# GNN kernel: layer-2 edge statistics of both chunks share one buffer and one short vector chain, and the order of dense and edge work is set per phase

A Trainium2 kernel in raw Bass, reviewed for correctness before it was run.

## The reference

~~~python
import numpy as np
import jax
import jax.numpy as jnp
def _softmax(x, axis=-1):
    return jax.nn.softmax(x, axis=axis)
def _gelu(x):
    return jax.nn.gelu(x, approximate=True)
def _silu(x):
    return jax.nn.silu(x)
def _sigmoid(x):
    return jax.nn.sigmoid(x)
def _layernorm(x, axis=-1, eps=1e-05):
    m = jnp.mean(x, axis=axis, keepdims=True)
    v = jnp.var(x, axis=axis, keepdims=True)
    return (x - m) / jnp.sqrt(v + eps)
def _scatter_add(tgt, idx, src, axis=0):
    return tgt.at[idx].add(src)
def _segment_sum(src, seg, n):
    return jax.ops.segment_sum(src, seg, n)
kernel_name = 'mk_gnn_resnorm_d4_gnn_r64_822c5d'
def setup_inputs(seed: int=0):
    np.random.seed(seed)
    _w = jnp.asarray
    def _rec_inputs():
        import jax
        import jax.numpy as jnp
        _gk = jax.random.key(seed)
        x = -0.0005121 + 1.001 * jax.random.normal(jax.random.fold_in(_gk, 1), (100000, 64), jnp.float32)
        src = jax.random.randint(jax.random.fold_in(_gk, 2), (25000,), 0, 100000, jnp.int32)
        dst = jnp.minimum((100000 * jax.random.uniform(jax.random.fold_in(_gk, 3), (25000,)) ** 2.0).astype(jnp.int32), 99999)
        _o = jnp.argsort(dst, stable=True)
        src = src[_o]
        dst = dst[_o]
        edge_attr_32 = 0.000216709 + 1.00012 * jax.random.normal(jax.random.fold_in(_gk, 12), (25000, 32), jnp.float32)
        return (x, src, dst, edge_attr_32)
    x, src, dst, edge_attr_32 = _rec_inputs()
    def _L0_gnn_setup():
        import jax, jax.numpy as jnp
        import numpy as np
        N_NODES = 50000
        N_EDGES = 12500
        D_NODE = 64
        D_EDGE = 32
        D_HID = 128
        def _mlp(x, W1, b1, W2, b2):
            return jax.nn.relu(x @ W1 + b1) @ W2 + b2
        key = jax.random.key(seed)
        ks = jax.random.split(key, 12)
        inp = {'nodes': jax.random.normal(ks[0], (N_NODES, D_NODE), dtype=jnp.float32), 'row': jax.random.randint(ks[1], (N_EDGES,), 0, N_NODES, dtype=jnp.int32), 'col': jax.random.randint(ks[2], (N_EDGES,), 0, N_NODES, dtype=jnp.int32), 'edge_features': jax.random.normal(ks[3], (N_EDGES, D_EDGE), dtype=jnp.float32)}
        d_in_msg = 2 * D_NODE + D_EDGE
        inp['mW1'] = jax.random.normal(ks[4], (d_in_msg, D_HID), dtype=jnp.float32) / np.sqrt(d_in_msg)
        inp['mb1'] = jnp.zeros((D_HID,), dtype=jnp.float32)
        inp['mW2'] = jax.random.normal(ks[5], (D_HID, D_NODE), dtype=jnp.float32) / np.sqrt(D_HID)
        inp['mb2'] = jnp.zeros((D_NODE,), dtype=jnp.float32)
        d_in_upd = 2 * D_NODE
        inp['uW1'] = jax.random.normal(ks[6], (d_in_upd, D_HID), dtype=jnp.float32) / np.sqrt(d_in_upd)
        inp['ub1'] = jnp.zeros((D_HID,), dtype=jnp.float32)
        inp['uW2'] = jax.random.normal(ks[7], (D_HID, D_NODE), dtype=jnp.float32) / np.sqrt(D_HID)
        inp['ub2'] = jnp.zeros((D_NODE,), dtype=jnp.float32)
        return inp
    _L0_gnn_all = _L0_gnn_setup()
    _L0_gnn_in = {k: v for k, v in _L0_gnn_all.items() if k in ('mW1', 'mb1', 'mW2', 'mb2', 'uW1', 'ub1', 'uW2', 'ub2')}
    del _L0_gnn_all
    def _L1_gnn_setup():
        import jax, jax.numpy as jnp
        import numpy as np
        N_NODES = 100000
        N_EDGES = 15625
        IN_DIM = 64
        OUT_DIM = 64
        key = jax.random.key(seed)
        k1, k2, k3, k4, k5 = jax.random.split(key, 5)
        feat = jax.random.normal(k1, (N_NODES, IN_DIM), dtype=jnp.float32)
        src = jax.random.randint(k2, (N_EDGES,), 0, N_NODES, dtype=jnp.int32)
        dst = jax.random.randint(k3, (N_EDGES,), 0, N_NODES, dtype=jnp.int32)
        W = 0.1 * jax.random.normal(k4, (OUT_DIM, IN_DIM), dtype=jnp.float32)
        b = jax.random.normal(k5, (OUT_DIM,), dtype=jnp.float32) * (1.0 / np.sqrt(IN_DIM))
        return {'feat': feat, 'src': src, 'dst': dst, 'W': W, 'b': b}
    _L1_gnn_all = _L1_gnn_setup()
    _L1_gnn_in = {k: v for k, v in _L1_gnn_all.items() if k in ('W', 'b')}
    del _L1_gnn_all
    def _L2_gnn_setup():
        import jax, jax.numpy as jnp
        import numpy as np
        N, E, F = (100000, 25000, 64)
        EPS = 1e-05
        key = jax.random.key(seed)
        k1, k2, k3 = jax.random.split(key, 3)
        h = jax.random.normal(k1, (N, F), dtype=jnp.float32)
        src = jax.random.randint(k2, (E,), 0, N, dtype=jnp.int64)
        dst = jax.random.randint(k3, (E,), 0, N, dtype=jnp.int64)
        gamma = jnp.ones((F,), dtype=jnp.float32)
        beta = jnp.zeros((F,), dtype=jnp.float32)
        return {'h': h, 'src': src, 'dst': dst, 'gamma': gamma, 'beta': beta}
    _L2_gnn_all = _L2_gnn_setup()
    _L2_gnn_in = {k: v for k, v in _L2_gnn_all.items() if k in ('gamma', 'beta')}
    del _L2_gnn_all
    def _L3_gnn_setup():
        import jax, jax.numpy as jnp
        import numpy as np
        N_NODES = 50000
        N_EDGES = 12500
        D_IN = 64
        D_OUT = 64
        key = jax.random.key(seed)
        k1, k2, k3, k4 = jax.random.split(key, 4)
        x = jax.random.normal(k1, (N_NODES, D_IN), dtype=jnp.float32)
        edge_index = jax.random.randint(k2, (2, N_EDGES), 0, N_NODES, dtype=jnp.int64)
        W_edge = jax.random.normal(k3, (2 * D_IN, D_OUT), dtype=jnp.float32) * (1.0 / np.sqrt(2 * D_IN))
        b_edge = jnp.zeros((D_OUT,), dtype=jnp.float32)
        W_res = jax.random.normal(k4, (D_IN, D_OUT), dtype=jnp.float32) * (1.0 / np.sqrt(D_IN))
        b_res = jnp.zeros((D_OUT,), dtype=jnp.float32)
        return {'x': x, 'edge_index': edge_index, 'W_edge': W_edge, 'b_edge': b_edge, 'W_res': W_res, 'b_res': b_res}
    _L3_gnn_all = _L3_gnn_setup()
    _L3_gnn_in = {k: v for k, v in _L3_gnn_all.items() if k in ('W_edge', 'b_edge', 'W_res', 'b_res')}
    del _L3_gnn_all
    return {'x': x, 'src': src, 'dst': dst, 'edge_attr_32': edge_attr_32, 'L0_gnn_mW1': _L0_gnn_in['mW1'], 'L0_gnn_mb1': _L0_gnn_in['mb1'], 'L0_gnn_mW2': _L0_gnn_in['mW2'], 'L0_gnn_mb2': _L0_gnn_in['mb2'], 'L0_gnn_uW1': _L0_gnn_in['uW1'], 'L0_gnn_ub1': _L0_gnn_in['ub1'], 'L0_gnn_uW2': _L0_gnn_in['uW2'], 'L0_gnn_ub2': _L0_gnn_in['ub2'], 'L1_gnn_W': _L1_gnn_in['W'], 'L1_gnn_b': _L1_gnn_in['b'], 'L2_gnn_gamma': _L2_gnn_in['gamma'], 'L2_gnn_beta': _L2_gnn_in['beta'], 'L3_gnn_W_edge': _L3_gnn_in['W_edge'], 'L3_gnn_b_edge': _L3_gnn_in['b_edge'], 'L3_gnn_W_res': _L3_gnn_in['W_res'], 'L3_gnn_b_res': _L3_gnn_in['b_res']}
def reference(x, src, dst, edge_attr_32, L0_gnn_mW1, L0_gnn_mb1, L0_gnn_mW2, L0_gnn_mb2, L0_gnn_uW1, L0_gnn_ub1, L0_gnn_uW2, L0_gnn_ub2, L1_gnn_W, L1_gnn_b, L2_gnn_gamma, L2_gnn_beta, L3_gnn_W_edge, L3_gnn_b_edge, L3_gnn_W_res, L3_gnn_b_res):
    import jax
    import jax.numpy as jnp
    def _L0_gnn_ref(nodes, row, col, edge_features, mW1, mb1, mW2, mb2, uW1, ub1, uW2, ub2):
        import jax, jax.numpy as jnp
        import numpy as np
        N_NODES = 50000
        N_EDGES = 12500
        D_NODE = 64
        D_EDGE = 32
        D_HID = 128
        def _mlp(x, W1, b1, W2, b2):
            return jax.nn.relu(x @ W1 + b1) @ W2 + b2
        msg_in = jnp.concatenate([nodes[row], nodes[col], edge_features], axis=-1)
        messages = _mlp(msg_in, mW1, mb1, mW2, mb2)
        aggregated = jax.ops.segment_sum(messages, col, num_segments=nodes.shape[0])
        upd_in = jnp.concatenate([nodes, aggregated], axis=-1)
        return _mlp(upd_in, uW1, ub1, uW2, ub2)
    def _L1_gnn_ref(feat, src, dst, W, b):
        import jax, jax.numpy as jnp
        import numpy as np
        N_NODES = 100000
        N_EDGES = 15625
        IN_DIM = 64
        OUT_DIM = 64
        msgs = feat[src]
        agg = jax.ops.segment_sum(msgs, dst, num_segments=feat.shape[0])
        return jnp.einsum('nd,od->no', agg, W) + b
    def _L2_gnn_ref(h, src, dst, gamma, beta):
        import jax, jax.numpy as jnp
        import numpy as np
        N, E, F = (100000, 25000, 64)
        EPS = 1e-05
        n_nodes, n_feat = h.shape
        one = jnp.ones_like(src, dtype=h.dtype)
        deg = jax.ops.segment_sum(one, dst, num_segments=n_nodes)
        src_h = h[src]
        s1 = h.sum(-1) + jax.ops.segment_sum(src_h.sum(-1), dst, num_segments=n_nodes)
        s2 = (h * h).sum(-1) + jax.ops.segment_sum((src_h * src_h).sum(-1), dst, num_segments=n_nodes)
        n_elem = (deg + 1.0) * n_feat
        mean = s1 / n_elem
        var = (s2 - n_elem * mean * mean) / (n_elem - 1.0)
        std = jnp.sqrt(jnp.clip(var, 0.0))
        has_msg = deg > 0
        mean = jnp.where(has_msg, mean, 0.0)
        std = jnp.where(has_msg, std, 0.0)
        norm_h = (h - mean[:, None]) / (std[:, None] + EPS)
        return gamma * norm_h + beta
    def _L3_gnn_ref(x, edge_index, W_edge, b_edge, W_res, b_res):
        import jax, jax.numpy as jnp
        import numpy as np
        N_NODES = 50000
        N_EDGES = 12500
        D_IN = 64
        D_OUT = 64
        src, dst = (edge_index[0], edge_index[1])
        x_i = x[dst]
        x_j = x[src]
        msg_in = jnp.concatenate([x_i, x_j - x_i], axis=-1)
        msg = jax.nn.relu(msg_in @ W_edge + b_edge)
        agg = jax.ops.segment_max(msg, dst, num_segments=x.shape[0])
        agg = jnp.where(jnp.isfinite(agg), agg, 0.0)
        return agg + x @ W_res + b_res
    edge_index = jnp.stack([src, dst])
    x = _layernorm(x + _L0_gnn_ref(x, src, dst, edge_attr_32, L0_gnn_mW1, L0_gnn_mb1, L0_gnn_mW2, L0_gnn_mb2, L0_gnn_uW1, L0_gnn_ub1, L0_gnn_uW2, L0_gnn_ub2), axis=-1)
    x = _layernorm(x + _L1_gnn_ref(x, src, dst, L1_gnn_W, L1_gnn_b), axis=-1)
    x = _layernorm(x + _L2_gnn_ref(x, src, dst, L2_gnn_gamma, L2_gnn_beta), axis=-1)
    x = _layernorm(x + _L3_gnn_ref(x, edge_index, L3_gnn_W_edge, L3_gnn_b_edge, L3_gnn_W_res, L3_gnn_b_res), axis=-1)
    return x
_drawn_inputs = setup_inputs
def setup_inputs(seed=0):
    import zlib
    import numpy as np
    out = dict(_drawn_inputs(seed))
    spreads = {'L0_gnn_mb1': (0.0, 0.749),
     'L0_gnn_mb2': (0.0, 0.482),
     'L0_gnn_ub1': (0.0, 0.1),
     'L0_gnn_ub2': (0.0, 0.1),
     'L2_gnn_gamma': (1.0, 0.2),
     'L2_gnn_beta': (0.0, 0.351),
     'L3_gnn_b_edge': (0.0, 0.474),
     'L3_gnn_b_res': (0.0, 0.1)}
    factors = {}
    for name, (base, spread) in spreads.items():
        noise = np.random.default_rng([zlib.crc32(name.encode()), seed]).standard_normal(out[name].shape)
        drawn = base * np.exp(spread * noise) if base else spread * noise
        out[name] = jnp.asarray(drawn.astype(out[name].dtype))
    for name, factor in factors.items():
        out[name] = (out[name] * factor).astype(out[name].dtype)
    return out
~~~

## The kernel before

This version passed the check below.

Parts that the change does not touch are left out, as marked.

~~~python
def build_gnn(nc, x, src, dst, edge_attr, mW1, mb1, mW2, mb2, uW1, ub1, uW2, ub2,
              W1, b1, gamma, beta, W_edge, b_edge, W_res, b_res, out):
    import concourse.bass as bass
    from concourse import mybir
    from contextlib import ExitStack
    f32 = mybir.dt.float32
    i32 = mybir.dt.int32
    ALU = mybir.AluOpType
    ACT = mybir.ActivationFunctionType
    AX = mybir.AxisListType
    N, D = x.shape
    E, DE = edge_attr.shape
    HID = mW1.shape[1]
    P = 125
    D2 = 2 * D
    CT = 4
    CE = CT * P
    NT = E // P
    STEPS = E // (2 * CE)
    R = 8
    BLOCKS = N // (P * R)
    HALF = NT // 2
    PA = 112
    EPS = 1e-5
    STD_EPS_INV = 1.0 / EPS
    FAR = 1048576.0
    N_WORKED = 12
    N_PLAIN = 11
    STAT_STEPS = 9
    LOW = -3.0e38
    assert BLOCKS == 4 * STEPS and NT == 2 * HALF and D2 == 128 and HID == 128
    tables = [nc.dram_tensor(f"edge_rows_{l}", (E, D2), f32, kind="Internal").ap() for l in range(3)]
    src_sorted = nc.dram_tensor("src_sorted", (E, 1), i32, kind="Internal").ap()
    dst_sorted = nc.dram_tensor("dst_sorted", (E, 1), i32, kind="Internal").ap()
    attr_sorted = nc.dram_tensor("attr_sorted", (E, DE), f32, kind="Internal").ap()
    slot_table = nc.dram_tensor("slot_table", (N, 1), f32, kind="Internal").ap()
    same_row = nc.dram_tensor("same_row", (1, E), f32, kind="Internal").ap()
    forget_row = nc.dram_tensor("forget_row", (1, E), f32, kind="Internal").ap()
    gather_view = [t.rearrange("e (k d) -> (e k) d", k=2) for t in tables]
    ctx = ExitStack()
    with ctx:
        def sb(name, shape, dt=f32):
            return ctx.enter_context(nc.sbuf_tensor(name, shape, dt))
        def sem(name):
            return ctx.enter_context(nc.semaphore(name))
        ident = sb("ident", [128, 128])
        ones_row = sb("ones_row", [1, CE])
        ones_col = sb("ones_col", [128, 1])
        ones2 = sb("ones2", [128, 2])
        center2 = sb("center2", [128, 128])
        w_upd_top = sb("w_upd_top", [128, 128])
        w_upd_bot = sb("w_upd_bot", [128, 128])
        w_upd_agg = sb("w_upd_agg", [128, 128])
# ... lines 54 to 93 left out
        slot_fill = sb("slot_fill", [P, NT])
        inv_n = sb("inv_n", [P, NT])
        inv_n1 = sb("inv_n1", [P, NT])
        disorder = sb("disorder", [HALF, 2, P])
        disorder_sum = sb("disorder_sum", [HALF, 1])
        disorder_i = sb("disorder_i", [1, 1], i32)
        SW = E // 20
# ... lines 101 to 122 left out
        d_inv = [sb(f"d_inv{l}", [P, R]) for l in range(4)]
        def two(name, shape, dt=f32):
            return [sb(f"{name}{c}", shape, dt) for c in range(2)]
        e_idx = two("e_idx", [P, 3 * CT], i32)
        e_val = two("e_val", [P, CT])
        e_slot = two("e_slot", [P, CT])
        e_rows = two("e_rows", [P, CT, D2])
        e_src = two("e_src", [P, CT, D2])
        e_attr = two("e_attr", [P, CT, DE])
        e_mask = two("e_mask", [128, CE])
        e_rowsT = two("e_rowsT", [128, CE])
        e_srcT = two("e_srcT", [128, CE])
        e_hid = two("e_hid", [128, CE])
        e_hidS = two("e_hidS", [128, CE])
        e_msg = two("e_msg", [D, CE])
        e_agg = two("e_agg", [128, CE])
        e_deg = two("e_deg", [1, CE])
        e_u = two("e_u", [P, 2 * CT, D])
        e_sq = two("e_sq", [P, 2 * CT, D])
        e_own = two("e_own", [P, CT, D])
        e_new = two("e_new", [P, 2 * CT, D])
        e_var = two("e_var", [P, 2 * CT])
        e_std = two("e_std", [P, 2 * CT])
        e_inv = two("e_inv", [P, 2 * CT])
        e_small = two("e_small", [P, 8, CT])
        bank = [ctx.enter_context(nc.psum_tensor(f"bank{i}", [128, 512], f32)) for i in range(8)]
        d_bank = bank[0:4]
        e_bank = [bank[4:6], bank[6:8]]
        k_zero = sem("k_zero")
        k_ident = sem("k_ident")
        ld_w = sem("ld_w")
        ld_p = sem("ld_p")
        ld_i = sem("ld_i")
        ld_o = sem("ld_o")
        copied = sem("copied")
        falls = sem("falls")
        falls_sum = sem("falls_sum")
        order_known = sem("order_known")
        in_order = sem("in_order")
        sort_in = sem("sort_in")
        sort_out = sem("sort_out")
        k_dve = sem("k_dve")
        k_flags = sem("k_flags")
        k_tr = sem("k_tr")
        k_idx = sem("k_idx")
        k_ready = sem("k_ready")
        flags_out = sem("flags_out")
        slots_clear = sem("slots_clear")
        out_done = sem("out_done")
        def pair(name):
            return [sem(f"{name}_{c}") for c in range(2)]
        slots_set = pair("slots_set")
        slot_idx = pair("slot_idx")
        slot_got = pair("slot_got")
        slot_kept = pair("slot_kept")
        src_known = sem("src_known")
        count_flag = pair("count_flag")
        count_scan = pair("count_scan")
        count_col = pair("count_col")
        count_kept = pair("count_kept")
        d_load, d_hm, d_relu, d_store = [
            sem(f"dense_{n}") for n in ("loaded", "hidden", "relu", "stored")]
        d_tr, d_ev, d_mm, d_us, d_sqs, d_vs, d_sd, d_iv, d_xs = [
            [sem(f"dense_{n}{l}") if l != 1 or n not in ("transposed", "evacuated", "product") else None for l in range(4)]
            for n in ("transposed", "evacuated", "product", "biased", "squared", "summed", "std", "inverse", "normed")]
        class Layer:
            pass
        L = [Layer() for _ in range(4)]
# ... lines 191 to 193 left out
        tr = pair("tr")
        scanned = pair("scanned")
        rowsT = pair("rowsT")
        prod = pair("prod")
        biased = pair("biased")
        sq = pair("sq")
        summed = pair("summed")
        std = pair("std")
        inv = pair("inv")
        new = pair("new")
        for l, y in enumerate(L):
            y.n0 = l * STEPS
            y.r0 = STEPS if l == 3 else 0
            y.s0 = (l - 1) * STEPS
        got_x = pair("got_x")
        got = pair("got")
        stored = pair("stored")
        scattered = pair("scattered")
        attr = pair("attr")
        attr_T = pair("attr_T")
        msg_hid = pair("msg_hid"); msg_relu = pair("msg_relu")
        msg_out = pair("msg_out"); msg_sb = pair("msg_sb")
        upd_hid = pair("upd_hid"); upd_relu = pair("upd_relu")
        src_sq = pair("src_sq"); own_sq = pair("own_sq")
        sums = pair("sums"); stat = pair("stat"); raw_std = pair("raw_std"); var_ok = pair("var_ok")
        scaled = pair("scaled"); scaled_tr = pair("scaled_tr"); scaled_T = pair("scaled_T")
        last_idx = pair("last_idx")
        srcT3 = pair("srcT3"); vz = pair("vz"); z_in = pair("z_in"); z_relu = pair("z_relu")
        block = ctx.enter_context(nc.Block())
        def in_turn(*chains):
            live = list(chains)
            while live:
                for chain in list(live):
                    if next(chain, "end") == "end":
                        live.remove(chain)
        base = {0: 1, "slots": STEPS + 1, 1: 2 * STEPS + 2, 2: 3 * STEPS + 3}
        def phases(eng, dense, layers, slots, after_slots=None):
            def dense_at(n):
                return [dense[l](n - l) for l in (3, 2, 1, 0) if not isinstance(n, int) or 0 <= n - l < BLOCKS]
            def run(first, peeled, step, last=0):
                for t in range(peeled):
                    step(first, t)
                with eng.Fori(peeled, STEPS - last) as t:
                    step(first, t)
                for t in range(STEPS - last, STEPS):
                    step(first, t)
            def layer_step(l):
                def step(first, t):
                    edges = [layers[l](t, c) for c in range(2)]
                    if l < 2:
                        in_turn(*dense_at(first + t), *edges)
                    elif l == 2:
                        in_turn(*edges, *dense_at(first + t))
                    else:
                        in_turn(*edges)
                return step
            def slots_step(first, t):
                in_turn(*dense_at(first + t), slots(t, 0), slots(t, 1))
            in_turn(*dense_at(0))
            run(base[0], 2, layer_step(0))
            run(base["slots"], 1, slots_step)
            if after_slots is not None:
                after_slots()
            in_turn(*dense_at(base[1] - 1))
            run(base[1], 1, layer_step(1))
            in_turn(*dense_at(base[2] - 1))
            run(base[2], 1, layer_step(2), last=3)
            run(0, 1, layer_step(3))
        def again(eng, s, per, t):
            if not isinstance(t, int) or t > 0:
                eng.wait_ge(s, per * t)
        def stepper(eng, s, per, t):
            done = [0]
            def step(ins):
                done[0] += 1
                ins.then_inc(s, 1)
                eng.wait_ge(s, per * t + done[0])
            return step
        def rows_dma(eng, o, i, s):
            eng.dma_start(o[0:PA], i[0:PA]).then_inc(s, 16)
            eng.dma_start(o[PA:P], i[PA:P]).then_inc(s, 16)
        def dense_rows(a, n):
            return a[bass.ds(n * (P * R), P * R), :].rearrange("(p r) d -> p r d", r=R)
        def edge_cols(a, t, c):
            return a[0:1, bass.ds(t * (2 * CE) + c * CE, CE)]
        def edge_rows(a, t, c):
            return a[bass.ds(t * (2 * CE) + c * CE, CE), :].rearrange("(j p) d -> p j d", p=P)
        def tile_cols(a, t, c):
            return a[:, bass.ds(t * (2 * CT) + c * CT, CT)]
        @block.sync
        def _(sp):
            def halves(a, lo):
                return a[lo:lo + 2 * HALF * P].rearrange("(g t p) -> t g p", g=2, p=P)
            sp.wait_ge(k_zero, 1)
            def load_dst(d, s):
                sp.dma_start(dst_i[:, :, :], halves(d, 0)).then_inc(s, 16)
                sp.dma_start(prev_i[0:1, 0, 1:P], d[0:P - 1].rearrange("(a p) -> a p", a=1)).then_inc(s, 16)
                sp.dma_start(prev_i[1:HALF, 0, :], d[P - 1:HALF * P - 1].rearrange("(t p) -> t p", p=P)).then_inc(s, 16)
                sp.dma_start(prev_i[:, 1, :], d[HALF * P - 1:E - 1].rearrange("(t p) -> t p", p=P)).then_inc(s, 16)
            load_dst(dst, ld_o)
            for o, i in ((dst_sorted, dst), (src_sorted, src)):
                sp.dma_start(o[:, 0].rearrange("(k m) -> k m", k=8), i.rearrange("(k m) -> k m", k=8)).then_inc(copied, 16)
            sp.dma_start(attr_sorted.rearrange("(k m) d -> k (m d)", k=200), edge_attr.rearrange("(k m) d -> k (m d)", k=200)).then_inc(copied, 16)
            sp.wait_ge(k_zero, 2)
            col = lambda a: a.rearrange("(p o) -> p o", o=1)
            for n, (o, i) in enumerate((
                (w_raw[:, 0, :], uW2), (w_raw[0:D, 1, :], W1),
                (w_raw[0:D, 2, :], W_res), (w_raw[D:D2, 2, :], W_res),
                (w_xi[0:D, :], W_edge[0:D, :]), (w_xj[0:D, :], W_edge[D:D2, :]),
                (col_gamma[0:D, :], col(gamma)), (col_gamma[D:D2, :], col(gamma)),
                (bias_raw[:, 0, :], ub2.partition_broadcast(128)), (bias_raw[:, 1, :], b1.partition_broadcast(128)),
                (bias_raw[:, 2, :], beta.partition_broadcast(128)), (bias_raw[:, 3, :], b_res.partition_broadcast(128)),
                (w_upd_top[0:D, :], uW1[0:D, :]), (w_upd_bot[D:D2, :], uW1[0:D, :]),
                (w_upd_agg[0:D, :], uW1[D:D2, :]),
# ... lines 308 to 331 left out
            def load(l, t, c):
# ... lines 333 to 339 left out
                else:
                    if l == 1:
                        again(sp, biased[c], 1, y.n0 + t)
                    elif l == 2:
                        again(sp, scaled_tr[c], 1, t)
                    else:
                        again(sp, tr[c], 1, y.n0 + t)
                    rows_dma(sp, e_rows[c], edge_rows(tables[l - 1], t, c), own_rows[c])
            def store(l, t, c):
                y = L[l]
                sp.wait_ge(new[c], y.n0 + t + 1)
                rows = e_new[c][:, :, :].rearrange("p (j k) d -> p j (k d)", k=2)
                rows_dma(sp, edge_rows(tables[l], t, c), rows, stored[c])
            def step(l, t, loaded=False):
                n = base[l] + t
                for c in range(2):
                    load(l, t, c)
                if not loaded and (not isinstance(n, int) or n < BLOCKS):
                    load_dense(n)
                if not isinstance(t, int) or t > 0:
                    for c in range(2):
                        store(l, t - 1, c)
                if not isinstance(n, int) or n >= 4:
                    store_dense(n - 4)
            def store_last(l):
# ... lines 365 to 369 left out
            def slots_step(t):
                for c in range(2):
                    again(sp, count_scan[c], 1, t)
                    sp.dma_start(e_mask[c][0:1, :], edge_cols(same_row, t, c)).then_inc(count_flag[c], 16)
                load_dense(base["slots"] + t)
                store_dense(base["slots"] + t - 4)
            load_dense(0)
            for t in range(3):
                step(0, t)
            with sp.Fori(3, STEPS) as t:
                step(0, t)
            store_last(0)
            slots_step(0)
            with sp.Fori(1, STEPS) as t:
                slots_step(t)
            load_dense(base[1] - 1)
            store_dense(base[1] - 5)
            all_stored(0)
            for c in range(2):
# ... lines 389 to 407 left out
            with sp.Fori(1, STEPS) as t:
                for c in range(2):
                    load(3, t, c)
            sp.wait_ge(d_store, 32 * BLOCKS)
            for c in range(2):
                sp.wait_ge(slots_set[c], 16 * CT * STEPS)
# ... lines 414 to 416 left out
        def _(pool):
# ... lines 418 to 432 left out
            pool.memset(ident[:, :], 0.0).then_inc(k_zero, 1)
            pool.iota(edge2_i[:, :], pattern=[[2 * P, NT]], base=0, channel_multiplier=2).then_inc(k_ident, 1)
            pool.wait_ge(k_zero, 2)
            pool.affine_select(out=ident[:, :], in_=ident[:, :], compare_op=ALU.not_equal, fill=1.0, base=0,
# ... lines 437 to 440 left out
            with pool.If(falling > 0):
# ... lines 442 to 453 left out
                with pool.Fori(0, NT) as t:
# ... lines 455 to 457 left out
                    with pool.Fori(0, E // SW) as b:
                        pool.dma_start(sort_i[:, :], dst[bass.ds(b * SW, SW)].partition_broadcast(P)).then_inc(sort_in, 16)
                        pool.drain()
                        pool.tensor_scalar(sort_cmp[:, :], sort_pos[:, :], sort_left[:, :], -0.5, ALU.is_lt, ALU.mult)
# ... lines 462 to 478 left out
                with pool.Fori(0, NT) as t:
                    pool.tensor_copy(sort_idx[:, :], sort_rank[:, bass.ds(t, 1)])
                    for k in range(2):
                        pool.tensor_copy(sort_val[:, k:k + 1], sort_key[:, k, bass.ds(t, 1)])
                    pool.dma_start(sort_attr[:, :], edge_attr.rearrange("(p t) d -> p t d", p=P)[:, bass.ds(t, 1), :].rearrange("p o d -> p (o d)")).then_inc(sort_out, 16)
                    pool.wait_ge(sort_out, 64 * t + 16)
                    pool.nop(nofuse=True)
                    pool.drain()
                    for table, i in ((dst_sorted, sort_val[:, 0:1]), (src_sorted, sort_val[:, 1:2]), (attr_sorted, sort_attr[:, :])):
                        pool.indirect_dma_start(out=table, out_offset=bass.IndirectOffsetOnAxis(ap=sort_idx[:, 0:1], axis=0),
                                                in_=i, in_offset=None).then_inc(sort_out, 16)
                    pool.wait_ge(sort_out, 64 * t + 64)
                    pool.nop(nofuse=True)
# ... lines 492 to 506 left out
            def layer0(t):
                for c in range(2):
# ... lines 509 to 515 left out
                    for j in range(CT):
                        scatter(slot_table, e_val[c][:, j:j + 1], c, 2 * CT + j, slots_set[c])
            def slots(t):
                for c in range(2):
                    again(pool, slot_kept[c], 1, t)
# ... lines 521 to 529 left out
            def results(t):
                for c in range(2):
                    again(pool, scattered[c], 16 * CT, t)
                    pool.tensor_copy(e_idx[c][:, CT:2 * CT], tile_cols(last_col, t, c)).then_inc(last_idx[c], 1)
                    pool.wait_ge(last_idx[c], t + 1)
                    pool.wait_ge(new[c], L[3].n0 + t + 1)
# ... lines 536 to 557 left out
            sources(3, 1)
            pool.wait_ge(d_store, 32 * BLOCKS)
            results(0)
            with pool.Fori(2, STEPS) as t:
# ... lines 562 to 565 left out
        def _(pe):
# ... lines 567 to 650 left out
            def transpose_sources(y, b1, c, t, width):
                pe.wait_ge(got[c], 16 * CT * (y.s0 + t) + 16 * CT)
                pe.nop(nofuse=True)
                for q in range(CT):
# ... lines 655 to 660 left out
            def layer1(t, c):
                y, (b0, b1) = L[1], e_bank[c]
                if isinstance(t, int):
                    pe.wait_ge(count_kept[c], STEPS)
                again(pe, scanned[c], 1, y.n0 + t)
# ... lines 666 to 670 left out
            def layer2(t, c):
                y, (b0, b1) = L[2], e_bank[c]
                again(pe, scaled_T[c], 1, t)
                pe.wait_ge(src_sq[c], t + 1)
# ... lines 675 to 677 left out
                for q in range(CT):
                    last = pe.matmul(b1[0:P, 2 * q:2 * q + 2], e_agg[c][:, q * P:(q + 1) * P], ones2[:, :], start=True, stop=True)
                last.then_inc(sums[c], 1)
                yield
                yield
                pe.wait_ge(scaled[c], t + 1)
                pair_transposes(b1, lambda q: e_rows[c][:, q, :], scaled_tr[c])
                yield
                pe.wait_ge(scaled_T[c], t + 1)
                again(pe, biased[c], 1, y.n0 + t)
                products(b0, D2, ((e_srcT[c], w_gamma[:, :]),), prod[c])
            def layer3(t, c):
                y, (b0, b1) = L[3], e_bank[c]
                transpose_rows(y, b0, c, t)
                transpose_sources(y, b1, c, t, D)
# ... lines 693 to 702 left out
        def _(act):
            act.wait_ge(k_ready, 1)
            def norm(o_sq, u, var, o_std, biased, squared, summed, stded, k):
                act.wait_ge(biased, k)
                act.activation(o_sq, u, ACT.Square).then_inc(squared, 1)
                yield
                act.wait_ge(summed, k)
                act.activation(o_std, var, ACT.Sqrt, bias=col_eps[0:P, :], scale=1.0 / D).then_inc(stded, 1)
            def dense_norm(l, n):
                return norm(d_sq[l][:, :, :], d_u[l][:, :, :], d_var[l][:, :], d_std[l][:, :],
                            d_us[l], d_sqs[l], d_vs[l], d_sd[l], n + 1)
            def evacuate(b, l, n):
# ... lines 715 to 742 left out
            def rows_T(l, t, c):
                act.wait_ge(tr[c], L[l].n0 + t + 1)
                act.activation(e_rowsT[c][:, :], e_bank[c][0][:, 0:CE], ACT.Copy).then_inc(rowsT[c], 1)
            def layer0(t, c):
                rows_T(0, t, c)
                yield
                act.wait_ge(msg_hid[c], t + 1)
                act.activation(e_hid[c][:, :], e_bank[c][0][:, 0:CE], ACT.Relu, bias=col_mb1[:, :]).then_inc(msg_relu[c], 1)
                yield
                act.wait_ge(msg_out[c], t + 1)
                act.activation(e_msg[c][:, :], e_bank[c][1][0:D, 0:CE], ACT.Identity, bias=col_mb2[:, :]).then_inc(msg_sb[c], 1)
                yield
                act.wait_ge(upd_hid[c], t + 1)
                act.activation(e_hid[c][:, :], e_bank[c][0][:, 0:CE], ACT.Relu, bias=col_ub1[:, :])
                act.activation(e_hidS[c][:, :], e_bank[c][1][:, 0:CE], ACT.Relu, bias=col_ub1[:, :]).then_inc(upd_relu[c], 1)
                yield
                yield from tail(0, t, c, 2 * CT)
            def layer1(t, c):
                yield
                yield from tail(1, t, c, 2 * CT)
            def layer2(t, c):
                act.wait_ge(got[c], 16 * CT * (L[2].s0 + t) + 16 * CT)
                act.activation(e_src[c][:, :, D:D2], e_src[c][:, :, 0:D], ACT.Square).then_inc(src_sq[c], 1)
                act.wait_ge(own_rows[c], 32 * (L[2].n0 - STEPS + t) + 32)
                act.activation(e_own[c][:, :, :], e_rows[c][:, :, 0:D], ACT.Square).then_inc(own_sq[c], 1)
                yield
                act.wait_ge(var_ok[c], t + 1)
                act.activation(e_small[c][:, 7, :], e_small[c][:, 6, :], ACT.Sqrt).then_inc(raw_std[c], 1)
                yield
                yield
                act.wait_ge(scaled_tr[c], t + 1)
                act.activation(e_srcT[c][:, :], e_bank[c][1][:, 0:CE], ACT.Copy).then_inc(scaled_T[c], 1)
                yield
                yield from tail(2, t, c, 2 * CT)
            def layer3(t, c):
                rows_T(3, t, c)
                yield
                act.wait_ge(z_in[c], t + 1)
                act.activation(e_hid[c][0:D, :], e_msg[c][:, :], ACT.Relu, bias=col_be[:, :]).then_inc(z_relu[c], 1)
                yield
                yield from tail(3, t, c, CT)
            phases(act, (dense0, dense1, dense2, dense3), (layer0, layer1, layer2, layer3), counts)
        @block.vector
        def _(dve):
            link = stepper(dve, k_dve, 0, 0)
            dve.wait_ge(ld_o, 16 * 4)
            link(dve.tensor_copy(dst_f[:, :, :], dst_i[:, :, :]))
            link(dve.tensor_copy(same_f[:, :, :], prev_i[:, :, :]))
            link(dve.tensor_tensor(disorder[:, :, :], same_f[:, :, :], dst_f[:, :, :], ALU.is_gt))
            dve.tensor_reduce(disorder_sum[:, :], disorder[:, :, :], AX.XY, ALU.add).then_inc(falls, 1)
            dve.wait_ge(falls_sum, 1)
            dve.tensor_copy(disorder_i[:, :], bank[4][0:1, 0:1]).then_inc(order_known, 1)
            dve.wait_ge(k_ident, 2)
            dve.wait_ge(ld_w, 16 * N_WORKED)
            def center(o, i, p0, p1):
                link(dve.tensor_reduce(row_mean[p0:p1, 0:1], i, AX.X, ALU.add))
                link(dve.tensor_scalar(row_mean[p0:p1, 1:2], row_mean[p0:p1, 0:1], -1.0 / D, None, ALU.mult))
                link(dve.tensor_scalar(o, i, row_mean[p0:p1, 1:2], None, ALU.add))
            center(w_out_a[:, 0:D], w_raw[:, 0, :], 0, 128)
            link(dve.tensor_copy(w_out_b[:, D:D2], w_out_a[:, 0:D]))
# ... lines 803 to 805 left out
            center(w_l1[0:D, 0:D], bank[3][0:D, 0:D], 0, D)
            link(dve.tensor_tensor(w_xi[0:D, :], w_xi[0:D, :], w_xj[0:D, :], ALU.subtract))
            link(dve.tensor_scalar(row_mean[:, 2:3], col_gamma[:, :], STD_EPS_INV, 1.0, ALU.mult, ALU.add))
            for h in range(2):
                a, b = h * D, (h + 1) * D
                center(center2[a:b, a:b], ident[a:b, a:b], a, b)
                link(dve.tensor_tensor(w_raw[a:b, 3, :], w_raw[a:b, 2, :], ident[a:b, a:b], ALU.add))
                center(w_l3[a:b, a:b], w_raw[a:b, 3, :], a, b)
                link(dve.tensor_scalar(w_gamma[a:b, a:b], center2[a:b, a:b], col_gamma[a:b, :], None, ALU.mult))
                if h == 1:
                    link(dve.tensor_scalar(w_gamma[a:b, a:b], w_gamma[a:b, a:b], STD_EPS_INV, None, ALU.mult))
                link(dve.tensor_scalar(w_l2_dense[a:b, a:b], center2[a:b, a:b], row_mean[a:b, 2:3], None, ALU.mult))
            for l in range(4):
                center(bias[l][:, 0, :], bias_raw[:, l, :], 0, 128)
# ... lines 820 to 828 left out
            link(dve.tensor_tensor(near_f[:, :, :], near_f[:, :, :], dst_f[:, :, :], ALU.is_equal))
            link(dve.tensor_scalar(forget_f[:, :, :], same_f[:, :, :], -LOW, LOW, ALU.mult, ALU.add))
            dve.scalar_tensor_tensor(last_f[:, :, :], near_f[:, :, :], FAR, dst_f[:, :, :], ALU.mult, ALU.add).then_inc(k_flags, 1)
            dve.wait_ge(k_tr, 2)
            for k, o in enumerate((dst_col, src_col, last_col)):
# ... lines 834 to 836 left out
            def norm(o_var, i_sq, o_inv, i_std, o_new, u, squared, summed, stded, inverted, normed, k):
                dve.wait_ge(squared, k)
                dve.tensor_reduce(o_var, i_sq, AX.X, ALU.add).then_inc(summed, 1)
                yield
                dve.wait_ge(stded, k)
                dve.reciprocal(o_inv, i_std).then_inc(inverted, 1)
                dve.wait_ge(inverted, k)
                width = u.shape[1]
                dve.tensor_tensor(o_new, u, o_inv.unsqueeze(2).to_broadcast([P, width, D]), ALU.mult).then_inc(normed, 1)
            def dense_norm(l, n):
                return norm(d_var[l][:, :], d_sq[l][:, :, :], d_inv[l][:, :], d_std[l][:, :], d_x[l][:, :, :], d_u[l][:, :, :],
                     d_sqs[l], d_vs[l], d_sd[l], d_iv[l], d_xs[l], n + 1)
            def from_psum(b, l, n):
# ... lines 850 to 879 left out
            def bias_rows(l, t, c):
# ... lines 881 to 883 left out
                if l == 1:
                    dve.wait_ge(own_rows[c], 32 * (y.n0 - STEPS + t) + 32)
                    dve.tensor_tensor(e_u[c][:, :, :], e_bank[c][0][0:P, :].rearrange("p (r d) -> p r d", d=D),
                                      e_rows[c][:, :, :].rearrange("p q (k d) -> p (q k) d", k=2), ALU.add).then_inc(biased[c], 1)
                    return
                if l == 2:
                    dve.tensor_tensor(e_u[c][:, :, :], e_bank[c][0][0:P, :].rearrange("p (r d) -> p r d", d=D),
                                      e_u[c][:, :, :], ALU.add).then_inc(biased[c], 1)
                    return
                dve.tensor_tensor(e_u[c][:, 0:width, :], e_bank[c][0][0:P, 0:width * D].rearrange("p (r d) -> p r d", d=D),
                                  bias[l][0:P, 0:width, :], ALU.add).then_inc(biased[c], 1)
            def tail(l, t, c):
# ... lines 896 to 911 left out
                                       op0, op1).then_inc(scanned[c], 1)
            def layer0(t, c):
                dve.wait_ge(tr[c], L[0].n0 + t + 1)
                dve.tensor_copy(e_srcT[c][0:DE, :], e_bank[c][1][0:DE, 0:CE]).then_inc(attr_T[c], 1)
                yield
                yield
                dve.wait_ge(msg_sb[c], t + 1)
                scan(0, t, c, e_agg[c], e_msg[c][:, :], e_agg[1 - c], D, ALU.mult, ALU.add)
                yield
                yield
                bias_rows(0, t, c)
                yield
                yield from tail(0, t, c)
            def layer1(t, c):
                dve.wait_ge(tr[c], L[1].n0 + t + 1)
                scan(1, t, c, e_agg[c], e_bank[c][1][0:D, 0:CE], e_agg[1 - c], D, ALU.mult, ALU.add)
                yield
                bias_rows(1, t, c)
                yield
                yield from tail(1, t, c)
            def layer2(t, c):
                dve.wait_ge(tr[c], L[2].n0 + t + 1)
                scan(2, t, c, e_agg[c], e_bank[c][1][:, 0:CE], e_agg[1 - c], D2, ALU.mult, ALU.add)
                yield
                own, own2, s1, s2, mean, prod1, var, dev = [e_small[c][:, k, :] for k in range(8)]
                step = stepper(dve, stat[c], STAT_STEPS, t)
                dve.wait_ge(own_rows[c], 32 * (L[2].n0 - STEPS + t) + 32)
                step(dve.tensor_reduce(own, e_rows[c][:, :, 0:D], AX.X, ALU.add))
                dve.wait_ge(own_sq[c], t + 1)
                step(dve.tensor_reduce(own2, e_own[c][:, :, :], AX.X, ALU.add))
                dve.wait_ge(sums[c], t + 1)
                got = e_bank[c][1][0:P, 0:2 * CT].rearrange("p (q k) -> p q k", k=2)
                dve.tensor_tensor(s2, got[:, :, 1], own2, ALU.add)
                step(dve.tensor_tensor(s1, got[:, :, 0], own, ALU.add))
                step(dve.tensor_tensor(mean, s1, tile_cols(inv_n, t, c), ALU.mult))
                step(dve.tensor_tensor(prod1, s1, mean, ALU.mult))
                step(dve.tensor_tensor(var, s2, prod1, ALU.subtract))
                dve.scalar_tensor_tensor(var, var, 0.0, tile_cols(inv_n1, t, c), ALU.max, ALU.mult).then_inc(var_ok[c], 1)
                dve.tensor_tensor(e_u[c][:, :, :], e_rows[c][:, :, :].rearrange("p q (k d) -> p (q k) d", k=2),
                                  bias[2][0:P, :, :], ALU.add)
                yield
                wide = lambda a: a.unsqueeze(2).to_broadcast([P, CT, D])
                step(dve.tensor_tensor(e_rows[c][:, :, 0:D], e_rows[c][:, :, 0:D], wide(mean), ALU.subtract))
                dve.wait_ge(raw_std[c], t + 1)
                step(dve.tensor_scalar(dev, dev, EPS, None, ALU.add))
                step(dve.reciprocal(dev, dev))
                dve.tensor_tensor(e_rows[c][:, :, 0:D], e_rows[c][:, :, 0:D], wide(dev), ALU.mult).then_inc(scaled[c], 1)
                yield
                yield
                bias_rows(2, t, c)
                yield
                yield from tail(2, t, c)
            def layer3(t, c):
                dve.wait_ge(tr[c], L[3].n0 + t + 1)
                dve.tensor_copy(e_srcT[c][0:D, :], e_bank[c][1][0:D, 0:CE]).then_inc(srcT3[c], 1)
                yield
                dve.wait_ge(vz[c], t + 1)
                scan(3, t, c, e_agg[c], e_bank[c][1][0:D, 0:CE], e_agg[1 - c], D, ALU.add, ALU.max)
                dve.wait_ge(scanned[c], L[3].n0 + t + 1)
                dve.tensor_tensor(e_msg[c][:, :], e_bank[c][0][0:D, 0:CE], e_agg[c][0:D, :], ALU.add).then_inc(z_in[c], 1)
                yield
                bias_rows(3, t, c)
                yield
                yield from tail(3, t, c)
            def counts(t, c):
                dve.wait_ge(count_flag[c], 16 * t + 16)
                if c == 1:
                    dve.wait_ge(count_scan[0], t + 1)
                else:
                    again(dve, count_scan[1], 1, t)
                again(dve, count_col[c], 1, t)
                dve.tensor_tensor_scan(e_deg[c][:, :], e_mask[c][0:1, :], ones_row[:, :], e_deg[1 - c][:, CE - 1:CE],
                                       ALU.mult, ALU.add).then_inc(count_scan[c], 1)
                yield
                dve.wait_ge(slot_got[c], 16 * CT * t + 16 * CT)
                dve.tensor_copy(tile_cols(slot_all, t, c), e_slot[c][:, :]).then_inc(slot_kept[c], 1)
                dve.wait_ge(count_col[c], t + 1)
                dve.tensor_scalar(tile_cols(inv_n, t, c), e_bank[c][1][0:P, 0:CT], float(D), float(D),
                                  ALU.mult, ALU.add).then_inc(count_kept[c], 1)
            def after_slots():
                for c in range(2):
                    dve.wait_ge(slot_kept[c], STEPS)
                    dve.wait_ge(count_kept[c], STEPS)
                link(dve.tensor_scalar(slot_fill[:, :], edge2[:, :], 2.0, None, ALU.add))
                link(dve.scalar_tensor_tensor(slot_fill[:, :], slot_all[:, :], 0.0, slot_fill[:, :], ALU.is_lt, ALU.mult))
                dve.tensor_tensor(source_row[:, :], slot_all[:, :], slot_fill[:, :], ALU.add).then_inc(src_known, 1)
                link(dve.tensor_scalar(inv_n1[:, :], inv_n[:, :], -1.0, None, ALU.add))
                link(dve.reciprocal(inv_n1[:, :], inv_n1[:, :]))
                link(dve.reciprocal(inv_n[:, :], inv_n[:, :]))
            phases(dve, (dense0, dense1, dense2, dense3), (layer0, layer1, layer2, layer3), counts, after_slots)
_INS = ['x', 'src', 'dst', 'edge_attr_32', 'L0_gnn_mW1', 'L0_gnn_mb1', 'L0_gnn_mW2', 'L0_gnn_mb2', 'L0_gnn_uW1',
        'L0_gnn_ub1', 'L0_gnn_uW2', 'L0_gnn_ub2', 'L1_gnn_W', 'L1_gnn_b', 'L2_gnn_gamma', 'L2_gnn_beta',
        'L3_gnn_W_edge', 'L3_gnn_b_edge', 'L3_gnn_W_res', 'L3_gnn_b_res']
def kernel(**inputs):
# ... lines 1006 to 1011 left out
    for name in _INS:
        a = _np.ascontiguousarray(inputs[name])
        arrays[f"in_{name}_dram"] = a
        args.append(nc.dram_tensor(f"in_{name}_dram", a.shape, _mybir.dt.from_np(a.dtype), kind="ExternalInput").ap())
    args.append(nc.dram_tensor("out_dram", inputs['x'].shape, _mybir.dt.float32, kind="ExternalOutput").ap())
    build_gnn(nc, *args)
    r = _run(nc, [arrays], core_ids=[0])
    return r.results[0]["out_dram"]
~~~

## The change

Layer 2 computes mean, variance and inverse deviation for two edge chunks per step on tiny [125, 4] operands. The change places both chunks side by side in `e_stat`, so that mean, variance, square root and reciprocal each run once per step on [125, 2, 4], with single `var_ok` and `raw_std` semaphores. It also replaces the fixed dense-first or edges-first order with an `order` table per phase, so that edge chains run ahead of some dense layers in phases 0 and 1. Phase 0 now peels three steps instead of two, so the first step that holds all four dense layers is static.

~~~diff
--- before.py
+++ after.py
@@ -25,9 +25,9 @@
     STD_EPS_INV = 1.0 / EPS
     FAR = 1048576.0
     N_WORKED = 12
     N_PLAIN = 11
-    STAT_STEPS = 9
+    STAT_STEPS = (6, 7)
     LOW = -3.0e38
     assert BLOCKS == 4 * STEPS and NT == 2 * HALF and D2 == 128 and HID == 128
     tables = [nc.dram_tensor(f"edge_rows_{l}", (E, D2), f32, kind="Internal").ap() for l in range(3)]
     src_sorted = nc.dram_tensor("src_sorted", (E, 1), i32, kind="Internal").ap()
@@ -143,9 +143,9 @@
         e_new = two("e_new", [P, 2 * CT, D])
         e_var = two("e_var", [P, 2 * CT])
         e_std = two("e_std", [P, 2 * CT])
         e_inv = two("e_inv", [P, 2 * CT])
-        e_small = two("e_small", [P, 8, CT])
+        e_stat = sb("e_stat", [P, 8, 2, CT])
         bank = [ctx.enter_context(nc.psum_tensor(f"bank{i}", [128, 512], f32)) for i in range(8)]
         d_bank = bank[0:4]
         e_bank = [bank[4:6], bank[6:8]]
         k_zero = sem("k_zero")
@@ -214,9 +214,9 @@
         msg_hid = pair("msg_hid"); msg_relu = pair("msg_relu")
         msg_out = pair("msg_out"); msg_sb = pair("msg_sb")
         upd_hid = pair("upd_hid"); upd_relu = pair("upd_relu")
         src_sq = pair("src_sq"); own_sq = pair("own_sq")
-        sums = pair("sums"); stat = pair("stat"); raw_std = pair("raw_std"); var_ok = pair("var_ok")
+        sums = pair("sums"); stat = pair("stat"); raw_std = sem("raw_std"); var_ok = sem("var_ok")
         scaled = pair("scaled"); scaled_tr = pair("scaled_tr"); scaled_T = pair("scaled_T")
         last_idx = pair("last_idx")
         srcT3 = pair("srcT3"); vz = pair("vz"); z_in = pair("z_in"); z_relu = pair("z_relu")
         block = ctx.enter_context(nc.Block())
@@ -226,11 +226,19 @@
                 for chain in list(live):
                     if next(chain, "end") == "end":
                         live.remove(chain)
         base = {0: 1, "slots": STEPS + 1, 1: 2 * STEPS + 2, 2: 3 * STEPS + 3}
+        order = {0: (3, 2, 1, "edges", 0), "slots": (3, 2, 1, 0, "edges"), 1: (3, 2, "edges", 1, 0),
+                 2: ("edges", 3, 2, 1, 0), "alone": (3, 2, 1, 0)}
         def phases(eng, dense, layers, slots, after_slots=None):
-            def dense_at(n):
-                return [dense[l](n - l) for l in (3, 2, 1, 0) if not isinstance(n, int) or 0 <= n - l < BLOCKS]
+            def dense_step(phase, n, edges=()):
+                chains = []
+                for k in order[phase]:
+                    if k == "edges":
+                        chains.extend(edges)
+                    elif not isinstance(n, int) or 0 <= n - k < BLOCKS:
+                        chains.append(dense[k](n - k))
+                in_turn(*chains)
             def run(first, peeled, step, last=0):
                 for t in range(peeled):
                     step(first, t)
                 with eng.Fori(peeled, STEPS - last) as t:
@@ -239,25 +247,23 @@
                     step(first, t)
             def layer_step(l):
                 def step(first, t):
                     edges = [layers[l](t, c) for c in range(2)]
-                    if l < 2:
-                        in_turn(*dense_at(first + t), *edges)
-                    elif l == 2:
-                        in_turn(*edges, *dense_at(first + t))
+                    if l < 3:
+                        dense_step(l, first + t, edges)
                     else:
                         in_turn(*edges)
                 return step
             def slots_step(first, t):
-                in_turn(*dense_at(first + t), slots(t, 0), slots(t, 1))
-            in_turn(*dense_at(0))
-            run(base[0], 2, layer_step(0))
+                dense_step("slots", first + t, [slots(t, 0), slots(t, 1)])
+            dense_step("alone", 0)
+            run(base[0], 3, layer_step(0))
             run(base["slots"], 1, slots_step)
             if after_slots is not None:
                 after_slots()
-            in_turn(*dense_at(base[1] - 1))
+            dense_step("alone", base[1] - 1)
             run(base[1], 1, layer_step(1))
-            in_turn(*dense_at(base[2] - 1))
+            dense_step("alone", base[2] - 1)
             run(base[2], 1, layer_step(2), last=3)
             run(0, 1, layer_step(3))
         def again(eng, s, per, t):
             if not isinstance(t, int) or t > 0:
@@ -279,8 +285,10 @@
         def edge_rows(a, t, c):
             return a[bass.ds(t * (2 * CE) + c * CE, CE), :].rearrange("(j p) d -> p j d", p=P)
         def tile_cols(a, t, c):
             return a[:, bass.ds(t * (2 * CT) + c * CT, CT)]
+        def step_cols(a, t):
+            return a[:, bass.ds(t * (2 * CT), 2 * CT)].rearrange("p (c q) -> p c q", c=2)
         @block.sync
         def _(sp):
             def halves(a, lo):
                 return a[lo:lo + 2 * HALF * P].rearrange("(g t p) -> t g p", g=2, p=P)
@@ -765,10 +773,11 @@
                 act.activation(e_src[c][:, :, D:D2], e_src[c][:, :, 0:D], ACT.Square).then_inc(src_sq[c], 1)
                 act.wait_ge(own_rows[c], 32 * (L[2].n0 - STEPS + t) + 32)
                 act.activation(e_own[c][:, :, :], e_rows[c][:, :, 0:D], ACT.Square).then_inc(own_sq[c], 1)
                 yield
-                act.wait_ge(var_ok[c], t + 1)
-                act.activation(e_small[c][:, 7, :], e_small[c][:, 6, :], ACT.Sqrt).then_inc(raw_std[c], 1)
+                if c == 1:
+                    act.wait_ge(var_ok, t + 1)
+                    act.activation(e_stat[:, 7, :, :], e_stat[:, 6, :, :], ACT.Sqrt).then_inc(raw_std, 1)
                 yield
                 yield
                 act.wait_ge(scaled_tr[c], t + 1)
                 act.activation(e_srcT[c][:, :], e_bank[c][1][:, 0:CE], ACT.Copy).then_inc(scaled_T[c], 1)
@@ -932,31 +941,33 @@
             def layer2(t, c):
                 dve.wait_ge(tr[c], L[2].n0 + t + 1)
                 scan(2, t, c, e_agg[c], e_bank[c][1][:, 0:CE], e_agg[1 - c], D2, ALU.mult, ALU.add)
                 yield
-                own, own2, s1, s2, mean, prod1, var, dev = [e_small[c][:, k, :] for k in range(8)]
-                step = stepper(dve, stat[c], STAT_STEPS, t)
+                own, own2, s1, s2, mean, prod1, var, dev = [e_stat[:, k, :, :] for k in range(8)]
+                step = stepper(dve, stat[c], STAT_STEPS[c], t)
                 dve.wait_ge(own_rows[c], 32 * (L[2].n0 - STEPS + t) + 32)
-                step(dve.tensor_reduce(own, e_rows[c][:, :, 0:D], AX.X, ALU.add))
+                step(dve.tensor_reduce(own[:, c, :], e_rows[c][:, :, 0:D], AX.X, ALU.add))
                 dve.wait_ge(own_sq[c], t + 1)
-                step(dve.tensor_reduce(own2, e_own[c][:, :, :], AX.X, ALU.add))
+                step(dve.tensor_reduce(own2[:, c, :], e_own[c][:, :, :], AX.X, ALU.add))
                 dve.wait_ge(sums[c], t + 1)
-                got = e_bank[c][1][0:P, 0:2 * CT].rearrange("p (q k) -> p q k", k=2)
-                dve.tensor_tensor(s2, got[:, :, 1], own2, ALU.add)
-                step(dve.tensor_tensor(s1, got[:, :, 0], own, ALU.add))
-                step(dve.tensor_tensor(mean, s1, tile_cols(inv_n, t, c), ALU.mult))
-                step(dve.tensor_tensor(prod1, s1, mean, ALU.mult))
-                step(dve.tensor_tensor(var, s2, prod1, ALU.subtract))
-                dve.scalar_tensor_tensor(var, var, 0.0, tile_cols(inv_n1, t, c), ALU.max, ALU.mult).then_inc(var_ok[c], 1)
+                of_sources = e_bank[c][1][0:P, 0:2 * CT].rearrange("p (q k) -> p q k", k=2)
+                dve.tensor_tensor(s2[:, c, :], of_sources[:, :, 1], own2[:, c, :], ALU.add)
+                step(dve.tensor_tensor(s1[:, c, :], of_sources[:, :, 0], own[:, c, :], ALU.add))
+                if c == 1:
+                    step(dve.tensor_tensor(mean, s1, step_cols(inv_n, t), ALU.mult))
+                    step(dve.tensor_tensor(prod1, s1, mean, ALU.mult))
+                    step(dve.tensor_tensor(var, s2, prod1, ALU.subtract))
+                    dve.scalar_tensor_tensor(var, var, 0.0, step_cols(inv_n1, t), ALU.max, ALU.mult).then_inc(var_ok, 1)
                 dve.tensor_tensor(e_u[c][:, :, :], e_rows[c][:, :, :].rearrange("p q (k d) -> p (q k) d", k=2),
                                   bias[2][0:P, :, :], ALU.add)
                 yield
                 wide = lambda a: a.unsqueeze(2).to_broadcast([P, CT, D])
-                step(dve.tensor_tensor(e_rows[c][:, :, 0:D], e_rows[c][:, :, 0:D], wide(mean), ALU.subtract))
-                dve.wait_ge(raw_std[c], t + 1)
-                step(dve.tensor_scalar(dev, dev, EPS, None, ALU.add))
-                step(dve.reciprocal(dev, dev))
-                dve.tensor_tensor(e_rows[c][:, :, 0:D], e_rows[c][:, :, 0:D], wide(dev), ALU.mult).then_inc(scaled[c], 1)
+                step(dve.tensor_tensor(e_rows[c][:, :, 0:D], e_rows[c][:, :, 0:D], wide(mean[:, c, :]), ALU.subtract))
+                if c == 0:
+                    dve.wait_ge(raw_std, t + 1)
+                    step(dve.tensor_scalar(dev, dev, EPS, None, ALU.add))
+                    step(dve.reciprocal(dev, dev))
+                dve.tensor_tensor(e_rows[c][:, :, 0:D], e_rows[c][:, :, 0:D], wide(dev[:, c, :]), ALU.mult).then_inc(scaled[c], 1)
                 yield
                 yield
                 bias_rows(2, t, c)
                 yield
~~~

## The check

The check is the build for the chip, then a run in the instruction-level simulator with its race detector on. The run must end, and the outputs must be finite and agree with the reference within bounds. The ways it can end:

A. it passes
B. a data race: two accesses to the same memory (SBUF, PSUM or DRAM) that nothing orders, a PSUM bank conflict among them
C. a semaphore race: a wait that different increments can meet, or an increment or clear that is not ordered with a wait and can change what the wait sees
D. deadlock or hang: instructions wait on each other for ever, whether the build finds the cycle, the simulator stops, or the run times out
E. NaN or inf turns up in an output or on the way
F. wrong values: finite, but they differ from the reference by more than the check allows
G. a read of memory that was never written or still holds another tile's data, or an access out of bounds
H. the build refuses the kernel: no space, an operand or instruction that the hardware rules do not allow, or a check of the builder such as low-precision accumulation
I. the chip stops the program with an error

## The review, before the run

**Counts on `stat`.** Chunk 0 steps `own`, `own2`, `s1`, the subtraction, the EPS add and the reciprocal, which is 6. Chunk 1 steps `own`, `own2`, `s1`, `mean`, `prod1`, `var` and the subtraction, which is 7. `STAT_STEPS = (6, 7)` matches, so `per * t + done` stays exact over all 25 trips. `var_ok` rises once per step on VectorE and `raw_std` once per step on ScalarE. Their waits of `t + 1` can be met only by that step's increment.

**Order inside a step on VectorE.** `in_turn` runs segment 1 of chunk 0 before segment 1 of chunk 1. Both halves of `s1`, `s2` and `own2` are therefore written before `mean` is computed. `s2` has no increment of its own, but the stepped `s1` after it on the same in-order engine covers it. The Trainium skill's VectorE page says a same-engine read-after-write needs a semaphore. Every such pair here has one: `mean`, `prod1` and `var` are stepped, and the reciprocal's wait on `stat[0]` precedes both multiplies. Chunk 1 needs no `raw_std` wait, because chunk 0's segment 2 has already waited.

**Reuse of `e_stat` across trips.**
- `var` is rewritten at t+1 after ScalarE's read at t, because VectorE waited on `raw_std`.
- `dev` is rewritten by ScalarE at t+1. By then ScalarE has passed `act.wait_ge(scaled_tr[c], t + 1)` for both chunks, which follows both multiplies through `scaled[c]`.
- `mean` is rewritten after both stepped subtractions.
- `e_own[c]` is rewritten by ScalarE after it waited on `var_ok`, which follows both `own2` reductions.

**`e_rows` and `e_u`.** The `e_u` addition reads `e_rows` before the subtraction overwrites it. At least one stepped wait lies between them for each chunk. For chunk 1 it is chunk 0's subtraction. ScalarE's squares are covered by `own_sq`.

**Deadlock in layer 2.** VectorE's chunk-1 segment 1 needs `own_rows[1]`, `own_sq[1]` and `sums[1]`. ScalarE gives `own_sq[1]` in segment 0, before its `var_ok` wait. TensorE's `sums[1]` needs the scans, the transposes and `src_sq`. ScalarE's Sqrt waits for `var_ok`, and VectorE's segment 2 then waits for `raw_std`. The chain has no cycle.

**PSUM.** The sums in `e_bank[c][1]` are read before `scaled[c]` allows TensorE to overwrite that bank. Each addition has one PSUM input.

**Dense order.** TensorE, ScalarE and VectorE all take their order from the same `phases`, so they agree. The relative dense order stays 3, 2, 1, 0. Edge chains use banks 4 to 7 and dense chains banks 0 to 3. In the visible edge chains each wait points to the same or an earlier round; for example, layer 0 puts `msg_sb` and its scan both in round 2, and `biased` and the square both in round 4. The SP loads and stores shown wait on the previous step's results.

Phase 2 already ran edges first, and the earlier phases ran dense first, so neither group appears to rely on the other for ordering. The dense bodies are not shown. A dense wait pointing to a later round of another engine could become a cycle in phase 0, where VectorE's round-2 scan needs ScalarE's round 2. This is the place that deserves the least trust.

**Coverage of dense blocks.** n runs 0, 1–25, 26–50, 51, 52–76, 77, 78–102, with the range filter in every static step. Phase 0 peels n = 1, 2, 3, then loops from n = 4, where all four layers are valid. Phase 2 loops t = 1–21, up to n = 99, and the last three steps are static.

**Shapes and build.** `step_cols` gives [125, 2, 4], the shape of `e_stat[:, k, :, :]`. Chunk slices give [125, 4], as before. `e_stat` takes the same 256 bytes per partition as the two old tiles, and two semaphores are saved. The distinct wait values (6t+k, 7t+k) grow slightly, a small risk for registers.

**Uninitialised reads and numerics.** All 8 columns of `var` are written before Sqrt reads them, and the arithmetic per element is unchanged.

Chances: A 0.88, B 0.04, C 0.01, D 0.03, E 0.005, F 0.015, G 0.005, H 0.01, I 0.005.

Forecast: A

## The result

The version passed the check.

## Why

**Shared statistics on VectorE.** `in_turn` advances chunk 0 and then chunk 1 in each round. Both halves of `own`, `own2`, `s1` and `s2` are written before chunk 1 reaches `step(dve.tensor_tensor(mean, s1, step_cols(inv_n, t), ALU.mult))`. The stepped `s1` addition of each chunk is waited for before that line. `s2` has no increment, but `s1` follows it on the same in-order engine, and the version before, which passed, relied on the same pair. With the joint block under `if c == 0`, `mean` would have read chunk 1's half of `s1` before its write: unwritten in trip 0, the previous step's values later (not run).

**The counts.** `STAT_STEPS = (6, 7)` equals the steps in the code.
- Chunk 0: `own`, `own2`, `s1`, the subtraction, the EPS addition, the reciprocal.
- Chunk 1: `own`, `own2`, `s1`, `mean`, `prod1`, `var`, the subtraction.

The wait is for `per * t + done[0]`. With 9 kept, chunk 0's first wait at t = 1 would be for 10 while `stat[0]` had reached 7, and VectorE would hang. With 5, that wait would be for 6, a value already reached in trip 0, so it would order nothing (neither run).

**The hand-over to ScalarE and back.** In code order, VectorE's round 1 of chunk 1 raises `var_ok`. ScalarE's round 1 of chunk 1 waits with `act.wait_ge(var_ok, t + 1)` and raises `raw_std`. VectorE's round 2 of chunk 0 waits with `dve.wait_ge(raw_std, t + 1)`. Each wait looks back to an earlier raise, so these three places form no cycle.

Chunk 0's round 2 comes before chunk 1's, and its reciprocal is stepped. Chunk 1 therefore reads a finished `dev` without a wait of its own. Had the `raw_std` block stood under `c == 1`, chunk 0's multiply would have read `dev` with nothing ordering it (not run).

**Reuse over trips.**
- `var`: VectorE has waited on `raw_std`, so the square root has read it before the next write.
- `dev`: ScalarE passes `act.wait_ge(scaled_tr[c], t + 1)` for both chunks before its next square root. That wait follows both multiplies through `scaled[c]`.
- `mean`: both subtractions that read it are stepped.
- `e_own[c]`: ScalarE writes it again only after `var_ok`, which follows both `own2` reductions.

**Dense order.** `dense_step` keeps 3, 2, 1, 0 among the dense layers and moves only the place of the edges. The static steps filter by `0 <= n - k < BLOCKS`. The loops hold n = 4 to 25, 27 to 50, 53 to 76 and 79 to 99, where all four layers are valid.

**What is not settled.** The pass shows that the new interleaving ends in the simulator and that its race detector found nothing unordered. The dense bodies and much of TensorE are left out above, so the reason cannot be traced line by line there. Nothing shows whether the third peeled step of phase 0 is needed: n = 3 already holds all four layers. No time was measured.

## On a chip

The pass gives values and ordering in a simulator; no run on a chip is shown, so neither the gain in time nor the result there is known. `s2` reaches its reader through the semaphore of the instruction behind it. The Trainium skill's page "VectorE: DVE Perf Modes" reports that a semaphore or one intervening VectorE instruction removed the stale same-engine reads it measured, which speaks for this pattern but was not measured on this kernel.

## The review in hindsight

The forecast was right. For the shared statistics it rested on counting the steps per chunk (6 and 7) against `per * t + done`, then following `var`, `dev`, `mean` and `e_own` each to the wait that stands before its next write.

Two steps were weaker than they read. "TensorE, ScalarE and VectorE all take their order from the same `phases`" is visible for ScalarE and VectorE, whose calls are printed; for TensorE it is an inference.

The review also argued: "Phase 2 already ran edges first, and the earlier phases ran dense first, so neither group appears to rely on the other for ordering." Phase 2 runs the edge chains of layer 2, so this says little about layer 0's edges between dense layers 1 and 0. The review did call this the place that deserves the least trust, and the pass is what closes it.

## What to carry to other kernels

When two chunks' short operations are merged into one, recount the increments of each chunk's semaphore separately: too large a factor per trip hangs, and too small a one lets an old count satisfy a new wait. Check that the merged instruction stands after the last chunk's producer and before the first chunk's consumer in the order the engine really runs. Then find, for every shared operand, the wait between a write and its reader, and the wait that precedes its next write. The Trainium skill's page "VectorE: DVE Perf Modes" gives the reason to ask this within one engine too: its drain alone does not make a read after a write safe.
